# A change to a kernel

A Trainium2 kernel in Tile. Each change is traced through the code before it is run; then its result is given, and at the end why.

## The inputs

From the reference program:

~~~python
kernel_name = 'mk_conv_preact_d1_conv_nchw32_a35970'
def setup_inputs(seed: int = 0):
    np.random.seed(seed)
    _w = jnp.asarray
    def _rec_inputs():
        import jax
        import jax.numpy as jnp
        _gk = jax.random.key(seed)
        x = -0.0002928 + 1 * jax.random.normal(jax.random.fold_in(_gk, 1), (8, 32, 128, 128), jnp.float32)
        return x
    x = _rec_inputs()
    def _L0_conv_setup():
        import jax, jax.numpy as jnp
        import numpy as np
        key = jax.random.key(seed)
        k1, k2, k3 = jax.random.split(key, 3)
        x = jax.random.normal(k1, (8, 32, 128, 128), dtype=jnp.float32)
        weight = jax.random.normal(k2, (32, 32, 3, 3), dtype=jnp.float32)
        bias = jax.random.normal(k3, (32,), dtype=jnp.float32)
        return {'x': x, 'weight': weight, 'bias': bias, 'stride': 1, 'padding': 1}
    _L0_conv_all = _L0_conv_setup()
    _L0_conv_in = {k: v for k, v in _L0_conv_all.items() if k in ('weight', 'bias', )}
    del _L0_conv_all
    return {
        "x": x,
        "L0_conv_weight": _L0_conv_in["weight"],
        "L0_conv_bias": _L0_conv_in["bias"],
    }
~~~

## The kernel

This version passes the check below.

~~~python
from contextlib import ExitStack
import concourse.bass as bass
import concourse.tile as tile
from concourse import mybir
from concourse._compat import with_exitstack
F32 = mybir.dt.float32
AF = mybir.ActivationFunctionType
ALU = mybir.AluOpType
P = 128
EPS = 1e-5
FFT = 256
STATS = 8
BANK = 512
NSIGN = 8
@with_exitstack
def conv_preact_kernel(
    ctx: ExitStack,
    tc: tile.TileContext,
    x: bass.AP,
    wb: bass.AP,
    out: bass.AP,
):
    nc = tc.nc
    NPAIR, _, _, H, W = x.shape
    B = 2 * NPAIR
    C = P // 4
    LO = (FFT - 2 * H) // 4 - 1
    N = H - LO
    ROWS = 11
    NCHUNK = N // ROWS
    NSTAT = H // STATS
    cpool = ctx.enter_context(tc.tile_pool(name="const", bufs=1))
    xpool = ctx.enter_context(tc.tile_pool(name="x", bufs=1))
    spool = ctx.enter_context(tc.tile_pool(name="small", bufs=2))
    ps_conv = ctx.enter_context(tc.tile_pool(name="ps_conv", bufs=2, space=bass.MemoryType.PSUM))
    ps_stat = ctx.enter_context(tc.tile_pool(name="ps_stat", bufs=1, space=bass.MemoryType.PSUM))
    pairs = [xpool.tile([P, 2, H, W], F32, name=f"x{pair}") for pair in range(NPAIR)]
    xts = [pairs[img // 2][:, img % 2] for img in range(B)]
    wb_sb = cpool.tile([C, 9 * C + 4 * (1 + NSIGN)], F32, name="wb_sb")
    for img in range(2):
        for half in range(2):
            rows = slice(half * H // 2, (half + 1) * H // 2)
            nc.sync.dma_start(xts[img][:, rows, :], x[0, :, img, rows, :])
            if img == 0 and half == 0:
                nc.sync.dma_start(wb_sb, wb)
    for img in range(2):
        nc.sync.dma_start(xts[2 + img], x[1, :, img])
    for pair in range(2, NPAIR):
        nc.sync.dma_start(pairs[pair], x[pair])
    pair = cpool.tile([P, P // 2, 2], F32, name="pair")
    nc.gpsimd.memset(pair, 0.125)
    nc.gpsimd.affine_select(
        out=pair, in_=pair, pattern=[[-2, P // 2], [0, 2]], base=0,
        channel_multiplier=1, compare_op=ALU.is_ge, fill=0.0,
    )
    nc.gpsimd.affine_select(
        out=pair, in_=pair, pattern=[[2, P // 2], [0, 2]], base=1,
        channel_multiplier=-1, compare_op=ALU.is_ge, fill=0.0,
    )
    w_sb = cpool.tile([P, 4 * P], F32, name="w_sb")
    nc.gpsimd.memset(w_sb, 0.0)
    eps = cpool.tile([P, 1], F32, name="eps")
    nc.vector.memset(eps, EPS * FFT * FFT)
    pair2 = pair.rearrange("p a b -> p (a b)")
    avg = cpool.tile([P, P], F32, name="avg")
    nc.vector.tensor_add(avg[:, 0 : 2 * C], pair2[:, 0 : 2 * C], pair2[:, 2 * C : 4 * C])
    nc.vector.tensor_add(avg[:, 2 * C : 3 * C], avg[:, 0:C], avg[:, C : 2 * C])
    for k in (0, 1, 3):
        nc.vector.tensor_copy(avg[:, k * C : (k + 1) * C], avg[:, 2 * C : 3 * C])
    warm = cpool.tile([P, 1], F32, name="warm")
    nc.scalar.activation(warm, eps, AF.Sqrt)
    bs_sb = cpool.tile([P, 1 + NSIGN], F32, name="bs_sb")
    bias_sb, signs = bs_sb[:, 0:1], bs_sb[:, 1:]
    taps = wb_sb[:, 0 : 9 * C].rearrange("p (a b o) -> p a b o", a=3, b=3)
    w6 = w_sb.rearrange("p (dr dc r q o) -> p dr dc r q o", dr=2, dc=2, r=2, q=2)
    places = {
        0: ((0, slice(0, 1), slice(2, 3)), (1, slice(0, 2), slice(0, 2))),
        1: ((0, slice(0, 2), slice(1, 3)), (1, slice(1, 2), slice(0, 1))),
    }
    for rin in range(2):
        for cin in range(2):
            q = 2 * rin + cin
            to = slice(q * C, (q + 1) * C)
            of = 9 * C + q * (1 + NSIGN)
            nc.scalar.activation(bs_sb[to, :], wb_sb[:, of : of + 1 + NSIGN], AF.Identity)
            for dr, r, a in places[rin]:
                for dc, c, b in places[cin]:
                    nc.scalar.activation(w6[to, dr, dc, r, c, :], taps[:, a, b, :], AF.Identity)
    gs = [cpool.tile([P, N, N], F32, name=f"g{k}") for k in range(2)]
    stats = [cpool.tile([P, NSTAT, 6], F32, name=f"stats{img}") for img in range(B)]
    mvs, ps_ms, pss = {}, {}, {}
    def take_stats(img, first, last):
        for s in range(first, last):
            nc.vector.bn_stats(
                stats[img][:, s, :],
                xts[img][:, STATS * s : STATS * (s + 1), :].rearrange("p h w -> p (h w)"),
            )
    def aggregate(img):
        mv = spool.tile([P, 2], F32, tag="mv", name=f"mv{img}")
        nc.vector.bn_aggr(mv, stats[img].rearrange("p n s -> p (n s)"))
        terms = spool.tile([P, NSIGN + 1], F32, tag="terms", name=f"terms{img}")
        nc.scalar.activation(terms[:, 0:NSIGN], signs, AF.Identity, scale=mv[:, 0:1])
        nc.scalar.activation(
            terms[:, NSIGN:], mv[:, 1:2], AF.Identity, bias=eps, scale=float(FFT * FFT)
        )
        mvs[img] = terms
    def group(img):
        ps_ms[img] = ps_stat.tile([P, NSIGN + 1], F32, tag="ps_m", name=f"ps_m{img}")
        nc.tensor.matmul(ps_ms[img], avg, mvs[img], start=True, stop=True)
    def normalize(img):
        xt, g, ps_m = xts[img], gs[img % 2], ps_ms[img]
        contrasts = ps_m[:, 1:NSIGN]
        square = spool.tile([P, NSIGN - 1], F32, tag="square", name=f"square{img}")
        var = spool.tile([P, 2], F32, tag="var", name=f"var{img}")
        nc.scalar.activation(square, contrasts, AF.Square, accum_out=var[:, 0:1])
        nc.vector.tensor_copy(var[:, 1:2], ps_m[:, NSIGN:])
        std = spool.tile([P, 1], F32, tag="std", name=f"std{img}")
        nc.scalar.activation(std, var[:, 0:1], AF.Sqrt, bias=var[:, 1:2])
        rstd = spool.tile([P, 2], F32, tag="rstd", name=f"rstd{img}")
        nc.vector.reciprocal(rstd[:, 0:1], std)
        nc.scalar.activation(rstd[:, 1:2], ps_m[:, 0:1], AF.Identity, scale=rstd[:, 0:1])
        for rows in (slice(0, ROWS + 1), slice(ROWS + 1, N)):
            nc.scalar.activation(
                g[:, rows, :], xt[:, LO + rows.start : LO + rows.stop, LO:W], AF.Identity,
                bias=rstd[:, 1:2], scale=rstd[:, 0:1],
            )
    def add_bias(img):
        xt = xts[img]
        low = xt[:, N:H, :].rearrange("p h w -> p (h w)")
        nc.scalar.activation(low, low, AF.Identity, bias=bias_sb)
        right = xt[:, 0:N, N:W]
        nc.scalar.activation(right, right, AF.Identity, bias=bias_sb)
    def multiply(img, n):
        g = gs[img % 2]
        if n == 0:
            pss[img] = ps_conv.tile([P, NCHUNK, BANK], F32, tag="ps", name=f"ps{img}")
        ps = pss[img][:, n, 0 : ROWS * N].rearrange("p (r w) -> p r w", w=N)
        for k in range(4):
            dr, dc = k // 2, k % 2
            rows = min(ROWS, N - dr - n * ROWS)
            top = n * ROWS + dr
            nc.tensor.matmul(
                ps[:, 0:rows, 0 : N - dc], w_sb[:, k * P : (k + 1) * P],
                g[:, top : top + rows, dc:N],
                start=(k == 0), stop=(k == 3),
            )
    def add(img, first, last):
        part = xts[img][:, first * ROWS : last * ROWS, 0:N]
        nc.vector.scalar_tensor_tensor(
            part.rearrange("p (n r) w -> p n r w", r=ROWS),
            in0=pss[img][:, first:last, 0 : ROWS * N].rearrange("p n (r w) -> p n r w", w=N),
            scalar=bias_sb, in1=part.rearrange("p (n r) w -> p n r w", r=ROWS),
            op0=ALU.add, op1=ALU.add,
        )
    def store(img, first, last):
        nc.sync.dma_start(out[img // 2, :, img % 2, first:last, :], xts[img][:, first:last, :])
    ps_w = ps_stat.tile([P, BANK], F32, tag="ps_w", name="ps_w")
    def keep_warm(first, times):
        piece = xts[0][:, first : first + STATS, :].rearrange("p h w -> p (h w)")
        for _ in range(times):
            nc.tensor.matmul(ps_w, avg, piece, start=True, stop=True)
    keep_warm(H // 2, 2)
    take_stats(0, 0, NSTAT)
    aggregate(0)
    group(0)
    keep_warm(0, 1)
    normalize(0)
    add_bias(0)
    take_stats(1, 0, NSTAT)
    for img in range(B):
        more = img + 1 < B
        multiply(img, 0)
        multiply(img, 1)
        if more:
            aggregate(img + 1)
        if img:
            add(img - 1, 0, NCHUNK)
            if img == 2 or img == 4:
                nc.sync.dma_start(out[img // 2 - 1], pairs[img // 2 - 1])
            elif img > 4:
                store(img - 1, 0, H)
        if more:
            group(img + 1)
            normalize(img + 1)
            add_bias(img + 1)
        multiply(img, 2)
        if img + 2 < B:
            take_stats(img + 2, 0, NSTAT)
    store(B - 1, N, H)
    add(B - 1, 0, 2)
    add(B - 1, 2, NCHUNK)
    store(B - 1, 0, N)
def kernel(x, L0_conv_weight, L0_conv_bias):
    import numpy as np
    import concourse.bacc as bacc
    from concourse.bass_utils import run_bass_kernel_spmd
    x = np.asarray(x)
    B, C, H, W = x.shape
    weight = np.asarray(L0_conv_weight)
    bits = [(-1.0) ** (np.arange(4 * C) // k % 2) for k in (2 * C, C, 1)]
    signs = -np.ones((4 * C, NSIGN), x.dtype)
    for k in range(1, NSIGN):
        signs[:, k] = FFT * np.prod([b for j, b in enumerate(bits) if k >> j & 1], axis=0)
    arrays = {
        "x_dram": np.ascontiguousarray(
            x.reshape(B // 2, 2, C, H // 2, 2, W // 2, 2).transpose(0, 4, 6, 2, 1, 3, 5)
        ).reshape(B // 2, 4 * C, 2, H // 2, W // 2),
        "wb_dram": np.concatenate(
            [
                weight.transpose(1, 2, 3, 0).reshape(C, 9 * C),
                np.concatenate(
                    [np.broadcast_to(np.asarray(L0_conv_bias).reshape(C, 1), (4, C, 1)),
                     signs.reshape(4, C, NSIGN)],
                    axis=2,
                ).transpose(1, 0, 2).reshape(C, 4 * (1 + NSIGN)),
            ],
            axis=1,
        ),
    }
    nc = bacc.Bacc("TRN2", target_bir_lowering=False, num_devices=1)
    args = [
        nc.dram_tensor(name, a.shape, mybir.dt.from_np(a.dtype), kind="ExternalInput").ap()
        for name, a in arrays.items()
    ]
    shape = arrays["x_dram"].shape
    args.append(nc.dram_tensor("out_dram", shape, F32, kind="ExternalOutput").ap())
    with tile.TileContext(nc) as tc, tc.manual_schedule():
        conv_preact_kernel(tc, *args)
    r = run_bass_kernel_spmd(nc, [arrays], core_ids=[0])
    out = np.asarray(r.results[0]["out_dram"]).reshape(B // 2, 2, 2, C, 2, H // 2, W // 2)
    return np.ascontiguousarray(out.transpose(0, 4, 3, 5, 1, 6, 2)).reshape(B, C, H, W)
~~~

## The check

Each version is built for the chip and then run in the instruction-level simulator with its race detector on. The run must end, and the outputs must be finite and agree with the reference within bounds. A version can fail by a data race, a semaphore race, a deadlock, NaN or inf, wrong values, a read of memory that it has not written, or a refusal by the build. The simulator fills memory that was never written with NaN and refuses most reads of bytes that still belong to an earlier tile. Tile gives a tile its slot at its first write; tiles of one tag take their slots in the order in which the code first writes them, while other ready work may be reordered; a deadlock over slots is found when the kernel is built.

## Change 1, to the kernel above

~~~diff
--- before.py
+++ after.py
@@ -1,8 +1,5 @@
-from contextlib import ExitStack
 import concourse.bass as bass
-import concourse.tile as tile
 from concourse import mybir
-from concourse._compat import with_exitstack
 F32 = mybir.dt.float32
 AF = mybir.ActivationFunctionType
 ALU = mybir.AluOpType
@@ -12,15 +9,49 @@
 STATS = 8
 BANK = 512
 NSIGN = 8
-@with_exitstack
-def conv_preact_kernel(
-    ctx: ExitStack,
-    tc: tile.TileContext,
-    x: bass.AP,
-    wb: bass.AP,
-    out: bass.AP,
-):
-    nc = tc.nc
+LANDED = 16
+class Queues:
+    def __init__(self, nc):
+        self.nc = nc
+        self.names = {"pe": nc.tensor, "dve": nc.vector, "act": nc.scalar, "pool": nc.gpsimd, "sp": nc.sync}
+        self.sems = {}
+        self.done = {}
+        self.seen = {name: {} for name in self.names}
+        for name in self.names:
+            if name != "sp":
+                self.sems[name] = nc.alloc_semaphore(f"done_{name}")
+                self.done[name] = 0
+    def semaphore(self, name):
+        self.sems[name] = self.nc.alloc_semaphore(name)
+        self.done[name] = 0
+    def _learn(self, name, token):
+        for of, value in token.items():
+            self.seen[name][of] = max(self.seen[name].get(of, 0), value)
+    def __call__(self, name, emit, *needs, mark=False, adds=None):
+        engine, seen = self.names[name], self.seen[name]
+        waits = {}
+        for token, of in needs:
+            if seen.get(of, 0) < token[of]:
+                waits[of] = max(waits.get(of, 0), token[of])
+        for token, of in needs:
+            self._learn(name, token)
+        waits = list(waits.items())
+        for of, value in waits[:-1]:
+            engine.wait_ge(self.sems[of], value)
+        op = emit(engine)
+        if waits:
+            of, value = waits[-1]
+            op.wait_op(self.sems[of], value, "sem-ge")
+        if adds is not None:
+            of, by = adds, LANDED
+        elif mark:
+            of, by = name, 1
+        else:
+            return None
+        op.then_inc(self.sems[of], by)
+        self.done[of] += by
+        return {**seen, of: self.done[of]}, of
+def conv_preact_kernel(nc: bass.Bass, x: bass.AP, wb: bass.AP, out: bass.AP):
     NPAIR, _, _, H, W = x.shape
     B = 2 * NPAIR
     C = P // 4
@@ -29,47 +60,63 @@
     ROWS = 11
     NCHUNK = N // ROWS
     NSTAT = H // STATS
-    cpool = ctx.enter_context(tc.tile_pool(name="const", bufs=1))
-    xpool = ctx.enter_context(tc.tile_pool(name="x", bufs=1))
-    spool = ctx.enter_context(tc.tile_pool(name="small", bufs=2))
-    ps_conv = ctx.enter_context(tc.tile_pool(name="ps_conv", bufs=2, space=bass.MemoryType.PSUM))
-    ps_stat = ctx.enter_context(tc.tile_pool(name="ps_stat", bufs=1, space=bass.MemoryType.PSUM))
-    pairs = [xpool.tile([P, 2, H, W], F32, name=f"x{pair}") for pair in range(NPAIR)]
+    def sbuf(name, *shape):
+        return nc.alloc_sbuf_tensor(name, list(shape), F32).ap()
+    def psum(name, *shape):
+        return nc.alloc_psum_tensor(name, list(shape), F32).ap()
+    put = Queues(nc)
+    pairs = [sbuf(f"x{pair}", P, 2, H, W) for pair in range(NPAIR)]
     xts = [pairs[img // 2][:, img % 2] for img in range(B)]
-    wb_sb = cpool.tile([C, 9 * C + 4 * (1 + NSIGN)], F32, name="wb_sb")
+    wb_sb = sbuf("wb_sb", C, 9 * C + 4 * (1 + NSIGN))
+    loaded = {}
+    def load(to, of):
+        name = f"load{len(put.sems)}"
+        put.semaphore(name)
+        return put("sp", lambda sp: sp.dma_start(to, of), adds=name)
     for img in range(2):
+        loaded[img] = []
         for half in range(2):
             rows = slice(half * H // 2, (half + 1) * H // 2)
-            nc.sync.dma_start(xts[img][:, rows, :], x[0, :, img, rows, :])
+            loaded[img].append((rows.stop, load(xts[img][:, rows, :], x[0, :, img, rows, :])))
             if img == 0 and half == 0:
-                nc.sync.dma_start(wb_sb, wb)
+                weights_in = load(wb_sb, wb)
     for img in range(2):
-        nc.sync.dma_start(xts[2 + img], x[1, :, img])
+        loaded[2 + img] = [(H, load(xts[2 + img], x[1, :, img]))]
     for pair in range(2, NPAIR):
-        nc.sync.dma_start(pairs[pair], x[pair])
-    pair = cpool.tile([P, P // 2, 2], F32, name="pair")
-    nc.gpsimd.memset(pair, 0.125)
-    nc.gpsimd.affine_select(
-        out=pair, in_=pair, pattern=[[-2, P // 2], [0, 2]], base=0,
-        channel_multiplier=1, compare_op=ALU.is_ge, fill=0.0,
+        loaded[2 * pair] = loaded[2 * pair + 1] = [(H, load(pairs[pair], x[pair]))]
+    def rows_in(img, last):
+        return [token for k, (_, token) in enumerate(loaded[img]) if k == 0 or loaded[img][k - 1][0] < last]
+    pair = sbuf("pair", P, P // 2, 2)
+    w_sb = sbuf("w_sb", P, 4 * P)
+    eps = sbuf("eps", P, 1)
+    avg = sbuf("avg", P, P)
+    warm = sbuf("warm", P, 1)
+    pair_ok = put("pool", lambda e: e.memset(pair, 0.125), mark=True)
+    for step, base in ((-1, 0), (1, 1)):
+        pair_ok = put(
+            "pool",
+            lambda e: e.affine_select(
+                out=pair, in_=pair, pattern=[[2 * step, P // 2], [0, 2]], base=base,
+                channel_multiplier=-step, compare_op=ALU.is_ge, fill=0.0,
+            ),
+            pair_ok, mark=True,
+        )
+    w_zero = put("pool", lambda e: e.memset(w_sb, 0.0), mark=True)
+    eps_ok = put("dve", lambda e: e.memset(eps, EPS * FFT * FFT), mark=True)
+    pair2 = pair.rearrange("p a b -> p (a b)")
+    sums = put(
+        "dve", lambda e: e.tensor_add(avg[:, 0 : 2 * C], pair2[:, 0 : 2 * C], pair2[:, 2 * C : 4 * C]),
+        pair_ok, mark=True,
     )
-    nc.gpsimd.affine_select(
-        out=pair, in_=pair, pattern=[[2, P // 2], [0, 2]], base=1,
-        channel_multiplier=-1, compare_op=ALU.is_ge, fill=0.0,
+    sums = put(
+        "dve", lambda e: e.tensor_add(avg[:, 2 * C : 3 * C], avg[:, 0:C], avg[:, C : 2 * C]), sums, mark=True
     )
-    w_sb = cpool.tile([P, 4 * P], F32, name="w_sb")
-    nc.gpsimd.memset(w_sb, 0.0)
-    eps = cpool.tile([P, 1], F32, name="eps")
-    nc.vector.memset(eps, EPS * FFT * FFT)
-    pair2 = pair.rearrange("p a b -> p (a b)")
-    avg = cpool.tile([P, P], F32, name="avg")
-    nc.vector.tensor_add(avg[:, 0 : 2 * C], pair2[:, 0 : 2 * C], pair2[:, 2 * C : 4 * C])
-    nc.vector.tensor_add(avg[:, 2 * C : 3 * C], avg[:, 0:C], avg[:, C : 2 * C])
     for k in (0, 1, 3):
-        nc.vector.tensor_copy(avg[:, k * C : (k + 1) * C], avg[:, 2 * C : 3 * C])
-    warm = cpool.tile([P, 1], F32, name="warm")
-    nc.scalar.activation(warm, eps, AF.Sqrt)
-    bs_sb = cpool.tile([P, 1 + NSIGN], F32, name="bs_sb")
+        avg_ok = put(
+            "dve", lambda e: e.tensor_copy(avg[:, k * C : (k + 1) * C], avg[:, 2 * C : 3 * C]), sums, mark=True
+        )
+    put("act", lambda e: e.activation(warm, eps, AF.Sqrt), eps_ok)
+    bs_sb = sbuf("bs_sb", P, 1 + NSIGN)
     bias_sb, signs = bs_sb[:, 0:1], bs_sb[:, 1:]
     taps = wb_sb[:, 0 : 9 * C].rearrange("p (a b o) -> p a b o", a=3, b=3)
     w6 = w_sb.rearrange("p (dr dc r q o) -> p dr dc r q o", dr=2, dc=2, r=2, q=2)
@@ -77,96 +124,145 @@
         0: ((0, slice(0, 1), slice(2, 3)), (1, slice(0, 2), slice(0, 2))),
         1: ((0, slice(0, 2), slice(1, 3)), (1, slice(1, 2), slice(0, 1))),
     }
-    for rin in range(2):
-        for cin in range(2):
-            q = 2 * rin + cin
-            to = slice(q * C, (q + 1) * C)
-            of = 9 * C + q * (1 + NSIGN)
-            nc.scalar.activation(bs_sb[to, :], wb_sb[:, of : of + 1 + NSIGN], AF.Identity)
-            for dr, r, a in places[rin]:
-                for dc, c, b in places[cin]:
-                    nc.scalar.activation(w6[to, dr, dc, r, c, :], taps[:, a, b, :], AF.Identity)
-    gs = [cpool.tile([P, N, N], F32, name=f"g{k}") for k in range(2)]
-    stats = [cpool.tile([P, NSTAT, 6], F32, name=f"stats{img}") for img in range(B)]
-    mvs, ps_ms, pss = {}, {}, {}
-    def take_stats(img, first, last):
-        for s in range(first, last):
-            nc.vector.bn_stats(
-                stats[img][:, s, :],
-                xts[img][:, STATS * s : STATS * (s + 1), :].rearrange("p h w -> p (h w)"),
+    def spread(to, of):
+        return put("act", lambda e: e.activation(to, of, AF.Identity), weights_in, w_zero, mark=True)
+    for q in range(4):
+        rin, cin = q // 2, q % 2
+        to = slice(q * C, (q + 1) * C)
+        of = 9 * C + q * (1 + NSIGN)
+        bias_ok = spread(bs_sb[to, :], wb_sb[:, of : of + 1 + NSIGN])
+        for dr, r, a in places[rin]:
+            for dc, c, b in places[cin]:
+                w_ok = spread(w6[to, dr, dc, r, c, :], taps[:, a, b, :])
+    gs = [sbuf(f"g{k}", P, N, N) for k in range(2)]
+    stats = [sbuf(f"stats{img}", P, NSTAT, 6) for img in range(B)]
+    mvs = [sbuf(f"mv{k}", P, 2) for k in range(B)]
+    terms = [sbuf(f"terms{k}", P, NSIGN + 1) for k in range(B)]
+    squares = [sbuf(f"square{k}", P, NSIGN - 1) for k in range(B)]
+    variances = [sbuf(f"var{k}", P, 2) for k in range(B)]
+    stds = [sbuf(f"std{k}", P, 1) for k in range(B)]
+    rstds = [sbuf(f"rstd{k}", P, 2) for k in range(B)]
+    pss = [psum(f"ps{k}", P, NCHUNK, BANK) for k in range(2)]
+    ps_ms = psum("ps_m", P, BANK)
+    ps_w = psum("ps_w", P, BANK)
+    stats_ok, terms_ok, group_ok, means_read, normal, conv_ok, biased, added = {}, {}, {}, {}, {}, {}, {}, {}
+    warm_ok = None
+    def take_stats(img):
+        for s in range(NSTAT):
+            stats_ok[img] = put(
+                "dve",
+                lambda e: e.bn_stats(
+                    stats[img][:, s, :],
+                    xts[img][:, STATS * s : STATS * (s + 1), :].rearrange("p h w -> p (h w)"),
+                ),
+                *rows_in(img, STATS * (s + 1)), mark=s == NSTAT - 1,
             )
     def aggregate(img):
-        mv = spool.tile([P, 2], F32, tag="mv", name=f"mv{img}")
-        nc.vector.bn_aggr(mv, stats[img].rearrange("p n s -> p (n s)"))
-        terms = spool.tile([P, NSIGN + 1], F32, tag="terms", name=f"terms{img}")
-        nc.scalar.activation(terms[:, 0:NSIGN], signs, AF.Identity, scale=mv[:, 0:1])
-        nc.scalar.activation(
-            terms[:, NSIGN:], mv[:, 1:2], AF.Identity, bias=eps, scale=float(FFT * FFT)
-        )
-        mvs[img] = terms
+        mv, t = mvs[img], terms[img]
+        mv_ok = put(
+            "dve", lambda e: e.bn_aggr(mv, stats[img].rearrange("p n s -> p (n s)")), stats_ok[img], mark=True
+        )
+        put("act", lambda e: e.activation(t[:, 0:NSIGN], signs, AF.Identity, scale=mv[:, 0:1]), mv_ok, bias_ok)
+        terms_ok[img] = put(
+            "act",
+            lambda e: e.activation(t[:, NSIGN:], mv[:, 1:2], AF.Identity, bias=eps, scale=float(FFT * FFT)),
+            mark=True,
+        )
     def group(img):
-        ps_ms[img] = ps_stat.tile([P, NSIGN + 1], F32, tag="ps_m", name=f"ps_m{img}")
-        nc.tensor.matmul(ps_ms[img], avg, mvs[img], start=True, stop=True)
+        group_ok[img] = put(
+            "pe",
+            lambda e: e.matmul(ps_ms[:, 0 : NSIGN + 1], avg, terms[img], start=True, stop=True),
+            terms_ok[img], avg_ok, *means_read.get(img - 1, ()), mark=True,
+        )
     def normalize(img):
-        xt, g, ps_m = xts[img], gs[img % 2], ps_ms[img]
-        contrasts = ps_m[:, 1:NSIGN]
-        square = spool.tile([P, NSIGN - 1], F32, tag="square", name=f"square{img}")
-        var = spool.tile([P, 2], F32, tag="var", name=f"var{img}")
-        nc.scalar.activation(square, contrasts, AF.Square, accum_out=var[:, 0:1])
-        nc.vector.tensor_copy(var[:, 1:2], ps_m[:, NSIGN:])
-        std = spool.tile([P, 1], F32, tag="std", name=f"std{img}")
-        nc.scalar.activation(std, var[:, 0:1], AF.Sqrt, bias=var[:, 1:2])
-        rstd = spool.tile([P, 2], F32, tag="rstd", name=f"rstd{img}")
-        nc.vector.reciprocal(rstd[:, 0:1], std)
-        nc.scalar.activation(rstd[:, 1:2], ps_m[:, 0:1], AF.Identity, scale=rstd[:, 0:1])
+        xt, g, var, std, rstd = xts[img], gs[img % 2], variances[img], stds[img], rstds[img]
+        square_ok = put(
+            "act",
+            lambda e: e.activation(squares[img], ps_ms[:, 1:NSIGN], AF.Square, accum_out=var[:, 0:1]),
+            group_ok[img], mark=True,
+        )
+        copied = put(
+            "dve", lambda e: e.tensor_copy(var[:, 1:2], ps_ms[:, NSIGN : NSIGN + 1]), square_ok, mark=True
+        )
+        std_ok = put(
+            "act", lambda e: e.activation(std, var[:, 0:1], AF.Sqrt, bias=var[:, 1:2]), square_ok, copied, mark=True
+        )
+        rstd_ok = put("dve", lambda e: e.reciprocal(rstd[:, 0:1], std), std_ok, mark=True)
+        shift_ok = put(
+            "act",
+            lambda e: e.activation(rstd[:, 1:2], ps_ms[:, 0:1], AF.Identity, scale=rstd[:, 0:1]),
+            rstd_ok, mark=True,
+        )
+        means_read[img] = (copied, shift_ok)
+        normal[img] = []
         for rows in (slice(0, ROWS + 1), slice(ROWS + 1, N)):
-            nc.scalar.activation(
-                g[:, rows, :], xt[:, LO + rows.start : LO + rows.stop, LO:W], AF.Identity,
-                bias=rstd[:, 1:2], scale=rstd[:, 0:1],
+            normal[img].append(
+                put(
+                    "act",
+                    lambda e: e.activation(
+                        g[:, rows, :], xt[:, LO + rows.start : LO + rows.stop, LO:W], AF.Identity,
+                        bias=rstd[:, 1:2], scale=rstd[:, 0:1],
+                    ),
+                    shift_ok, *rows_in(img, H), *conv_ok.get(img - 2, ()), mark=True,
+                )
             )
     def add_bias(img):
         xt = xts[img]
         low = xt[:, N:H, :].rearrange("p h w -> p (h w)")
-        nc.scalar.activation(low, low, AF.Identity, bias=bias_sb)
         right = xt[:, 0:N, N:W]
-        nc.scalar.activation(right, right, AF.Identity, bias=bias_sb)
+        free = [*normal[img]] + ([warm_ok] if img == 0 else [])
+        biased[img] = [
+            put("act", lambda e: e.activation(part, part, AF.Identity, bias=bias_sb), *free, mark=True)
+            for part in (low, right)
+        ]
     def multiply(img, n):
         g = gs[img % 2]
-        if n == 0:
-            pss[img] = ps_conv.tile([P, NCHUNK, BANK], F32, tag="ps", name=f"ps{img}")
-        ps = pss[img][:, n, 0 : ROWS * N].rearrange("p (r w) -> p r w", w=N)
+        ps = pss[img % 2][:, n, 0 : ROWS * N].rearrange("p (r w) -> p r w", w=N)
         for k in range(4):
             dr, dc = k // 2, k % 2
             rows = min(ROWS, N - dr - n * ROWS)
             top = n * ROWS + dr
-            nc.tensor.matmul(
-                ps[:, 0:rows, 0 : N - dc], w_sb[:, k * P : (k + 1) * P],
-                g[:, top : top + rows, dc:N],
-                start=(k == 0), stop=(k == 3),
+            needs = [w_ok, normal[img][min(n, 1)]] + added.get(img - 2, [])
+            ok = put(
+                "pe",
+                lambda e: e.matmul(
+                    ps[:, 0:rows, 0 : N - dc], w_sb[:, k * P : (k + 1) * P],
+                    g[:, top : top + rows, dc:N],
+                    start=(k == 0), stop=(k == 3),
+                ),
+                *needs, mark=k == 3,
             )
+        conv_ok[img] = [ok]
     def add(img, first, last):
-        part = xts[img][:, first * ROWS : last * ROWS, 0:N]
-        nc.vector.scalar_tensor_tensor(
-            part.rearrange("p (n r) w -> p n r w", r=ROWS),
-            in0=pss[img][:, first:last, 0 : ROWS * N].rearrange("p n (r w) -> p n r w", w=N),
-            scalar=bias_sb, in1=part.rearrange("p (n r) w -> p n r w", r=ROWS),
-            op0=ALU.add, op1=ALU.add,
-        )
-    def store(img, first, last):
-        nc.sync.dma_start(out[img // 2, :, img % 2, first:last, :], xts[img][:, first:last, :])
-    ps_w = ps_stat.tile([P, BANK], F32, tag="ps_w", name="ps_w")
+        part = xts[img][:, first * ROWS : last * ROWS, 0:N].rearrange("p (n r) w -> p n r w", r=ROWS)
+        ps = pss[img % 2][:, first:last, 0 : ROWS * N].rearrange("p n (r w) -> p n r w", w=N)
+        ok = put(
+            "dve",
+            lambda e: e.scalar_tensor_tensor(part, in0=ps, scalar=bias_sb, in1=part, op0=ALU.add, op1=ALU.add),
+            *conv_ok[img], bias_ok, mark=True,
+        )
+        added.setdefault(img, []).append(ok)
+    put.semaphore("stored")
+    def store(to, of, *needs):
+        return put("sp", lambda sp: sp.dma_start(to, of), *needs, adds="stored")
+    def finished(*imgs):
+        return [token for img in imgs for token in (*biased[img], *added[img])]
     def keep_warm(first, times):
         piece = xts[0][:, first : first + STATS, :].rearrange("p h w -> p (h w)")
         for _ in range(times):
-            nc.tensor.matmul(ps_w, avg, piece, start=True, stop=True)
+            ok = put(
+                "pe", lambda e: e.matmul(ps_w, avg, piece, start=True, stop=True),
+                avg_ok, *rows_in(0, H), mark=True,
+            )
+        return ok
     keep_warm(H // 2, 2)
-    take_stats(0, 0, NSTAT)
+    take_stats(0)
     aggregate(0)
     group(0)
-    keep_warm(0, 1)
+    warm_ok = keep_warm(0, 1)
     normalize(0)
     add_bias(0)
-    take_stats(1, 0, NSTAT)
+    take_stats(1)
     for img in range(B):
         more = img + 1 < B
         multiply(img, 0)
@@ -176,20 +272,29 @@
         if img:
             add(img - 1, 0, NCHUNK)
             if img == 2 or img == 4:
-                nc.sync.dma_start(out[img // 2 - 1], pairs[img // 2 - 1])
+                store(out[img // 2 - 1], pairs[img // 2 - 1], *finished(img - 2, img - 1))
             elif img > 4:
-                store(img - 1, 0, H)
+                store(out[(img - 1) // 2, :, (img - 1) % 2], xts[img - 1], *finished(img - 1))
         if more:
             group(img + 1)
             normalize(img + 1)
             add_bias(img + 1)
         multiply(img, 2)
         if img + 2 < B:
-            take_stats(img + 2, 0, NSTAT)
-    store(B - 1, N, H)
+            take_stats(img + 2)
+    xt, to = xts[B - 1], out[NPAIR - 1, :, 1]
+    store(to[:, N:H, :], xt[:, N:H, :], biased[B - 1][0])
     add(B - 1, 0, 2)
     add(B - 1, 2, NCHUNK)
-    store(B - 1, 0, N)
+    stored = store(to[:, 0:N, :], xt[:, 0:N, :], biased[B - 1][1], *added[B - 1])
+    seen = {**put.seen["sp"]}
+    for of, value in stored[0].items():
+        seen[of] = max(seen.get(of, 0), value)
+    assert all(seen.get(of, 0) == done for of, done in put.done.items()), (seen, put.done)
+    nc.sync.wait_ge(put.sems["stored"], put.done["stored"])
+    numbers = sorted(sem.num for sem in put.sems.values())
+    assert numbers == list(range(numbers[0], numbers[0] + len(numbers)))
+    nc.sync.sem_clear(range(numbers[0], numbers[-1] + 1))
 def kernel(x, L0_conv_weight, L0_conv_bias):
     import numpy as np
     import concourse.bacc as bacc
@@ -224,8 +329,7 @@
     ]
     shape = arrays["x_dram"].shape
     args.append(nc.dram_tensor("out_dram", shape, F32, kind="ExternalOutput").ap())
-    with tile.TileContext(nc) as tc, tc.manual_schedule():
-        conv_preact_kernel(tc, *args)
+    conv_preact_kernel(nc, *args)
     r = run_bass_kernel_spmd(nc, [arrays], core_ids=[0])
     out = np.asarray(r.results[0]["out_dram"]).reshape(B // 2, 2, 2, C, 2, H // 2, W // 2)
     return np.ascontiguousarray(out.transpose(0, 4, 3, 5, 1, 6, 2)).reshape(B, C, H, W)
~~~

### Trace

1. The diff, hunk by hunk.
- Imports: Tile is dropped.
- `Queues`: semaphores `done_pe/dve/act/pool` (+1 per `mark`), DMA semaphores (+16), tokens that carry the issuer's `seen`.
- Pools become static tensors; each of 9 loads gets its own semaphore; `rows_in` picks load tokens.
- Constants `pair`, `w_sb`, `eps`, `avg`, `warm` get waits.
- `spread` fills `bs_sb` and `w6`; small tiles become per-image; `pss` is two tensors, `ps_ms` and `ps_w` one bank each.
- `take_stats` to `add` and `keep_warm` get waits.
- Stores share `stored`; the tail asserts, waits and clears.
- `kernel` calls the function without `TileContext`.

2. Numbers. H = W = 64, LO = 31, N = 33, NCHUNK = 3, NSTAT = 8, B = 8. PSUM takes 3 + 3 + 1 + 1 = 8 banks, exactly all, each tensor a multiple of 2 KiB. SBUF holds 128 KiB of `pairs`, about 8.5 KiB of `gs` and a few KiB more. Lambdas run inside `put`, so loop variables bind in time.

3. Is `seen` sound? It is learned only from `needs`; a token is `{**seen, of: done}`, so an engine's own marks enter `seen` only after a wait. When several waits arise, all but one are standalone `wait_ge` ahead of the instruction. Every token names an instruction already emitted, so no wait cycle can form.

4. Loads. `rows_in(0, 8..32)` gives the first half only, since `32 < last` is false; from last = 40 both halves are given. Images 2 to 7 have one token. Each semaphore is waited at 16 only.

5. Constants. Pool counts: memset 1, selects 2 and 3, each waiting on the one before, `w_zero` 4. DVE counts: `eps_ok` 1, adds 2 and 3, copies 4, 5, 6. The copies overwrite `avg[:, 0:64]`, read by add 3, and wait on `sums` = 3. `avg_ok` = 6 is the last copy. The Trainium skill, "PSUM — Partial Sum Buffer", states that ScalarE and VectorE queues are strict FIFO, that matmuls complete in program order, and that an engine-attached increment fires on completion. All increments of `done_dve` come from that queue, so 6 covers copies 4 and 5.

6. `spread` marks ACT 1 to 20; `bias_ok` = 16, `w_ok` = 20. The writes into `w6` are disjoint: for rin = 0, (dr 0, r 0) and (dr 1, r 0..1). Each waits on `weights_in` and `w_zero`. The `warm` activation makes ACT learn dve 1, which covers the later `bias=eps` read.

7. `aggregate(0)`. Stats mark dve 7 on s = 7; `bn_aggr` waits 7 and marks 8. The first activation waits dve 8 and act 16 and is unmarked. The second has no needs, but reads `mv` behind that wait on the same queue and marks act 21. Does `group(0)` see `t[:, 0:8]`? It waits act 21, the count of the later FIFO instruction, as in step 5.

8. The `ps_ms` bank. `group(0)` marks pe 3. Square (act 22) waits pe 3; the DVE copy waits act 22 and marks dve 9; Sqrt waits act 22 and dve 9 (act 23); reciprocal waits act 23 (dve 10); the shift reads `ps_ms[:, 0:1]` after dve 10 (act 24). The readers never overlap. `group(1)` waits `means_read[0]`, dve 9 and act 24. `ps_w` is a separate bank with TensorE as its only user.

9. Image 0 in `xts`. `keep_warm(0, 1)` marks pe 4 and reads rows 0..7; the earlier pair read rows 32..39. `add_bias(0)` waits act 25, act 26 and pe 4 before writing rows 33..63 and the right strip. The `bn_stats` reads lie behind `mv_ok`, already learned by ACT. `low` and `right` are disjoint; `bias_sb` is covered by act 16.

10. `multiply`. Chunk 0 reads `g` rows 0..11, which is `normal[0]`. Chunks 1 and 2 read rows 11..22 and 22..32 and wait `normal[1]`. For n = 2, dr = 1, rows = 10 and top = 23. `added[img-2]` exists when needed: `add(0)` is emitted in trip 1, before `multiply(2, 0)`; `add(5)` in trip 6, before `multiply(7, 0)`.

11. Can `normalize(img+1)` overwrite `g` early? In trip 1, `normalize(2)` writes `gs[0]` and waits `conv_ok[0]`, set by `multiply(0, 2)` in trip 0. In trip 6, `normalize(7)` waits `conv_ok[5]`, also the third chunk. The earlier ACT write of that buffer lies in the same token's `seen`.

12. `add(img-1)` writes `xt[0:33, 0:33]`, which overlaps the corner 31..32 read by `normalize`. Its need `conv_ok` carries `normal[1]`, and ACT had itself learned the load tokens and `stats_ok`. It reads `pss[(img-1) % 2]` while TensorE writes the other tensor. At the end both adds on image 7 wait for `multiply(7, 2)` and touch disjoint rows.

13. Stores. Trip 2 stores pair 0 after `finished(0, 1)`, trip 4 pair 1, trips 5 to 7 images 4, 5, 6. The first tail store sends rows 33..63 after `biased[7][0]`, while the adds and `right` write rows 0..32 only. The last store waits `biased[7][1]` and `added[7]`. The destinations are disjoint and cover `out`.

14. Do seven DMAs on `stored` make an ambiguous wait? The Trainium skill, "DMA: Bandwidth & Descriptors", warns that a partial count on a shared semaphore can be met by a later DMA. The single wait here is 7 × 16 = 112, which needs every increment.

15. The asserts. Last marks: ACT `biased[7][1]`, DVE the second `add(7)`, PE `multiply(7, 2)` carried in the add token, pool 4 carried from `spread` through ACT tokens. The load of `pairs[3]` is learned by DVE in `take_stats(6)` and by ACT through `mv_ok`; the other loads of `x` likewise, and `weights_in` is learned by ACT in `spread`. `stored` comes from `stored[0]`. All 14 counts match. Contiguous numbers depend on `alloc_semaphore`, whose lines are not printed; no other semaphore is allocated between these calls.

16. Is `sem_clear` ordered after every increment and wait? SP has waited for the final ACT, DVE and `stored` counts. PE's last wait precedes its last mark, which `add(7, 0, 2)` waited for. Pool's waits precede count 4. Every wait sits on or before an instruction that those final counts cover, and the range holds no semaphore still to be raised.

17. Weighing. Every shared buffer has a token on its path, and the arithmetic is unchanged. The riskiest access is the read of the unmarked `t[:, 0:NSIGN]` by `group`, closed by `terms_ok[img]` on the next ACT instruction; next is the final clear, closed by `nc.sync.wait_ge(put.sems["stored"], put.done["stored"])`. The remaining risk is in builder behaviour outside the printed lines. The forecast is a pass.

Verdict before the run: it passes the check (chance of passing: 77 in 100).

### Result

The version passed the check. It also gave the right result on a Trainium2 chip.

## Why change 1 passed

A near version failed with a data race:

~~~text
PsumBankConflict: PSUM bank conflict (core 0): Activation READ(ps_m) and the earlier DVE READ(ps_m) both use PSUM bank 6, partitions 0-31, and nothing orders them: the earlier instruction is DVE instruction #16 and engine Activation is only synchronized with DVE instructions through #15.
Prior Instruction I-109 : DVE TensorCopy wait:S[done_pe]>=3 out=[dt.float32@var0_set+1:[[2, 128], [1, 1]]] in=[dt.float32@ps_m_set+8:[[512, 128], [1, 1]]]  update:S[done_dve]++1
[cut]
~~~

From that version to this one:

~~~diff
--- before.py
+++ after.py
@@ -183,5 +183,5 @@
         )
         copied = put(
-            "dve", lambda e: e.tensor_copy(var[:, 1:2], ps_ms[:, NSIGN : NSIGN + 1]), group_ok[img], mark=True
+            "dve", lambda e: e.tensor_copy(var[:, 1:2], ps_ms[:, NSIGN : NSIGN + 1]), square_ok, mark=True
         )
         std_ok = put(
~~~

The weakest place is the `ps_ms` bank in `normalize`. ScalarE reads `ps_ms[:, 1:NSIGN]` and VectorE reads `ps_ms[:, NSIGN : NSIGN + 1]`. These are two reads of disjoint columns with no data dependency.

The rule is in the Trainium skill, "PSUM — Partial Sum Buffer": two engines on one bank and quadrant at once raise an error, reads against reads and disjoint columns included. The message applies the same rule. In the Tile kernel, Tile serialized this pair itself. Here the need `square_ok` in `copied` does it, and the shift follows through `std_ok` and `rstd_ok`.

The near version gave `copied` the need `group_ok[img]`. The message matches:
- I-109 waits `S[done_pe]>=3`, which is two `keep_warm` marks plus `group(0)`.
- It reads `ps_m_set+8` into `var0_set+1`.
- Bank 6 follows the six banks of `pss`.
- DVE #16 comes after 1 memset, 2 adds, 3 copies, 8 `bn_stats` and `bn_aggr`, which is #15. ScalarE learned #15 through `mv_ok`.

The ScalarE instruction is cut from the message. It is likely the Square, because the shift waits on `rstd_ok`, which is later than #16. No chip run of the near version is shown.

The trace in hindsight. The forecast was right. Step 8 decided it: "the DVE copy waits act 22" is the line the near version lacked, though step 17 did not rank it riskiest.

At least three steps name needs as waits where the code emits none. Step 8 says "`group(1)` waits `means_read[0]`, dve 9 and act 24". TensorE already holds act 26 and dve 10 from `normal[0]`, so the only wait emitted is act 29, `terms_ok[1]`. Step 11 does the same: `normalize(2)` and `normalize(7)` emit no wait for `conv_ok`, because ScalarE already holds a later `done_pe` count from `group_ok[img]`. In step 6 only the first `spread` emits the waits on `weights_in` and `w_zero`. The order still holds in all three.

Steps 5 and 7 inferred completion order from FIFO queues; the race detector accepted it, and the chip's result was right. Step 15 rested on the unprinted `alloc_semaphore`; the build shows that both asserts held.

To carry over. When Tile's synchronization is replaced by hand-written semaphores, list every ScalarE, VectorE and TensorE access to each PSUM bank. Check that each cross-engine pair is chained, including two reads of disjoint columns that both wait only on the producing matmul.
